# A change to a kernel

A Trainium2 kernel in Tile for eight cores. Each change is traced through the code before it is run; then its result is given, and at the end why.

## The reference

~~~python
import numpy as np
import jax
import jax.numpy as jnp
def _softmax(x, axis=-1):
    return jax.nn.softmax(x, axis=axis)
def _gelu(x):
    return jax.nn.gelu(x, approximate=True)
def _silu(x):
    return jax.nn.silu(x)
def _sigmoid(x):
    return jax.nn.sigmoid(x)
def _layernorm(x, axis=-1, eps=1e-05):
    m = jnp.mean(x, axis=axis, keepdims=True)
    v = jnp.var(x, axis=axis, keepdims=True)
    return (x - m) / jnp.sqrt(v + eps)
def _scatter_add(tgt, idx, src, axis=0):
    return tgt.at[idx].add(src)
def _segment_sum(src, seg, n):
    return jax.ops.segment_sum(src, seg, n)
kernel_name = 'mk_adj_resnorm_d2_adj_r2_215f1f'
def setup_float32(seed: int=0):
    np.random.seed(seed)
    _w = jnp.asarray
    def _rec_inputs():
        import jax
        import jax.numpy as jnp
        _gk = jax.random.key(0)
        x = -0.000929 + 1 * jax.random.normal(jax.random.fold_in(_gk, 1), (4096, 128), jnp.float32)
        _w = (1.0 + jnp.arange(4096, dtype=jnp.float32)) ** (-0.5)
        _w = _w / _w.mean()
        _pij = jnp.clip(0.000488281 * _w[:, None] * _w[None, :], 0.0, 1.0)
        _a = jax.random.uniform(jax.random.fold_in(_gk, 2), (4096, 4096)) < _pij
        _a = jnp.logical_or(_a, jnp.eye(4096, dtype=bool))
        _af = _a.astype(jnp.float32)
        adj = _af
        return (x, adj)
    x, adj = _rec_inputs()
    def _L0_gnn_setup():
        import jax, jax.numpy as jnp
        import numpy as np
        N = 4096
        D = 128
        EDGE_P = 0.005
        key = jax.random.key(0)
        kx, ka, kb = jax.random.split(key, 3)
        x = jax.random.normal(kx, (N, D), dtype=jnp.float32)
        adj = (jax.random.uniform(ka, (N, N)) < EDGE_P).astype(jnp.float32)
        adj = jnp.maximum(adj, jnp.eye(N, dtype=jnp.float32))
        beta = jax.random.uniform(kb, (1,), dtype=jnp.float32)
        return {'x': x, 'adj': adj, 'beta': beta}
    _L0_gnn_all = _L0_gnn_setup()
    _L0_gnn_in = {k: v for k, v in _L0_gnn_all.items() if k in ('beta',)}
    del _L0_gnn_all
    def _L1_gnn_setup():
        import jax, jax.numpy as jnp
        import numpy as np
        N = 5000
        IN_C = 128
        OUT_C = 128
        key = jax.random.key(0)
        k1, k2, k3 = jax.random.split(key, 3)
        x = jax.random.normal(k1, (N, IN_C), dtype=jnp.float32)
        edge_index = jax.random.uniform(k2, (N, N), dtype=jnp.float32)
        limit = float(np.sqrt(6.0 / (IN_C + OUT_C)))
        weight = jax.random.uniform(k3, (IN_C, OUT_C), dtype=jnp.float32, minval=-limit, maxval=limit)
        return {'x': x, 'edge_index': edge_index, 'weight': weight}
    _L1_gnn_all = _L1_gnn_setup()
    _L1_gnn_in = {k: v for k, v in _L1_gnn_all.items() if k in ('weight',)}
    del _L1_gnn_all
    return {'x': x, 'adj': adj, 'L0_gnn_beta': _L0_gnn_in['beta'], 'L1_gnn_weight': _L1_gnn_in['weight']}
def reference_float32(x, adj, L0_gnn_beta, L1_gnn_weight):
    import jax
    import jax.numpy as jnp
    def _L0_gnn_ref(x, adj, beta):
        import jax, jax.numpy as jnp
        import numpy as np
        N = 4096
        D = 128
        EDGE_P = 0.005
        norm2 = jnp.linalg.norm(x, axis=1, keepdims=True)
        cos = beta[0] * (x @ x.T) / (norm2 @ norm2.T + 1e-07)
        masked = cos + (1.0 - adj) * -1000000000.0
        P = jax.nn.softmax(masked, axis=1)
        return P @ x
    def _L1_gnn_ref(x, edge_index, weight):
        import jax, jax.numpy as jnp
        import numpy as np
        N = 5000
        IN_C = 128
        OUT_C = 128
        support = jnp.matmul(x, weight)
        output = jnp.matmul(edge_index, support)
        return output
    x = _layernorm(x + _L0_gnn_ref(x, adj, L0_gnn_beta), axis=-1)
    x = _layernorm(x + _L1_gnn_ref(x, adj, L1_gnn_weight), axis=-1)
    return x
_drawn_inputs = setup_float32
def setup_float32(seed=0):
    import zlib
    import numpy as np
    out = dict(_drawn_inputs(seed))
    spreads = {}
    factors = {}
    for name, (base, spread) in spreads.items():
        noise = np.random.default_rng([zlib.crc32(name.encode()), seed]).standard_normal(out[name].shape)
        drawn = base * np.exp(spread * noise) if base else spread * noise
        out[name] = jnp.asarray(drawn.astype(out[name].dtype))
    for name, factor in factors.items():
        out[name] = (out[name] * factor).astype(out[name].dtype)
    return out
def setup_inputs():
    return {k: jnp.asarray(v).astype(jnp.bfloat16) for k, v in setup_float32(0).items()}
def reference(**inputs):
    out = reference_float32(**{k: v.astype(jnp.float32) for k, v in inputs.items()})
    return jax.tree.map(lambda v: v.astype(jnp.bfloat16), out)
~~~

## The kernel

This version passes the check below.

~~~python
from contextlib import ExitStack
from concourse import bass, mybir
from concourse.libnrt import PhysicalAddress, get_dma_mask_from_physical, logical_to_physical_core_id
from concourse.masks import make_identity
N, D, NC, P = 4096, 128, 8, 128
R = N // NC
NB = R // P
NT = N // P
BETA_FAR = 0x4181
F32 = mybir.dt.float32
BF = mybir.dt.bfloat16
ALU = mybir.AluOpType
ACT = mybir.ActivationFunctionType
ENG = mybir.EngineType
AX = mybir.AxisListType.X
def physical(arm, logical):
    core = logical_to_physical_core_id(logical, arm.node_id_4, trn_type="TRN2")
    return PhysicalAddress.from_phys(core, node_id=arm.node_id_4)
def engines_to(src, dst):
    return get_dma_mask_from_physical(src.phys, dst.phys)
def input_shard_spec():
    mesh = ("core_a", "core_b", "hbm")
    return {"x": (mesh, None), "adj": (mesh, None)}
def true_max_attention(tc, work, ps_s, ps_t, ident, x_aug, x_own, adjT, beta_t, keep):
    nc = tc.nc
    xs = work.tile([P, NT, D], BF, name="sl_xs", tag="sl_xs", bufs=1)
    xrT = work.tile([P, N], BF, name="sl_xrT", tag="sl_xrT", bufs=1)
    njb = work.tile([P, N], F32, name="sl_njb", tag="sl_njb", bufs=1)
    lg = work.tile([P, N], F32, name="sl_lg", tag="sl_lg", bufs=1)
    eb = work.tile([P, N], BF, name="sl_eb", tag="sl_eb", bufs=1)
    ownT = work.tile([P, P], BF, name="sl_ownT", tag="sl_ownT", bufs=1)
    ones = work.tile([P, P], F32, name="sl_ones", tag="sl_ones", bufs=1)
    betaf = work.tile([P, 1], F32, name="sl_beta", tag="sl_beta", bufs=1)
    length = work.tile([P, 1], F32, name="sl_len", tag="sl_len", bufs=1)
    ss = work.tile([P, 1], F32, name="sl_ss", tag="sl_ss", bufs=1)
    sq = work.tile([P, D], F32, name="sl_sq", tag="sl_sq", bufs=1)
    dg = work.tile([P, P], F32, name="sl_dg", tag="sl_dg", bufs=1)
    dn = work.tile([P, R], F32, name="sl_dn", tag="sl_dn", bufs=1)
    mk = work.tile([P, R], F32, name="sl_mk", tag="sl_mk", bufs=1)
    et = work.tile([P, P], BF, name="sl_et", tag="sl_et", bufs=1)
    acc = work.tile([P, D], F32, name="sl_acc", tag="sl_acc", bufs=1)
    pt = ps_t.tile([P, NB, P], BF, name="sl_pt", tag="pt")
    pf = ps_t.tile([P, P], F32, name="sl_pf", tag="pt")
    ps = ps_s.tile([P, R], F32, name="sl_s", tag="s")
    nc.vector.tensor_copy(betaf[:], beta_t[:])
    nc.vector.memset(ones[:], 1.0)
    nc.vector.tensor_copy(xs[:].rearrange("p (c b) d -> p b c d", b=NB), x_aug[:, :, :, 0:D])
    def rows(tile, k, n=D):
        return tile[:, bass.ds(k, 1), 0:n].rearrange("p a d -> p (a d)")
    def measure(src):
        nc.vector.tensor_mul(sq[:], src, src)
        nc.vector.reduce_sum(ss[:], sq[:], axis=AX)
        nc.vector.tensor_scalar_add(ss[:], ss[:], 1e-30)
        nc.scalar.activation(ss[:], ss[:], ACT.Ln)
        nc.scalar.activation(length[:], ss[:], ACT.Exp, scale=0.5)
    def turned(dst, src):
        nc.tensor.transpose(pt[:, 0, :], src, ident[:])
        nc.vector.tensor_copy(dst, pt[:, 0, :])
    with tc.For_i(0, NT) as t:
        measure(rows(xs, t))
        turned(xrT[:, bass.ds(t * P, P)], rows(xs, t))
        nc.vector.tensor_scalar_mul(dg[:], ident[:], length[:])
        nc.tensor.matmul(pf[:], lhsT=ones[:], rhs=dg[:], start=True, stop=True)
        nc.vector.tensor_copy(njb[:, bass.ds(t * P, P)], pf[:])
    with tc.For_i(0, NB) as b:
        measure(rows(x_own, b))
        turned(ownT[:], rows(x_own, b))
        with tc.For_i(0, NC) as c:
            q = bass.ds(c * R, R)
            nc.tensor.matmul(ps[:], lhsT=ownT[:], rhs=xrT[:, q], start=True, stop=True)
            nc.vector.tensor_scalar(
                out=dn[:], in0=njb[:, q], scalar1=length[:], scalar2=1e-7, op0=ALU.mult, op1=ALU.add
            )
            nc.vector.reciprocal(dn[:], dn[:])
            nc.vector.scalar_tensor_tensor(
                out=lg[:, q], in0=ps[:], scalar=betaf[:], in1=dn[:], op0=ALU.mult, op1=ALU.mult
            )
            for k in range(NB):
                src = adjT[:, bass.ds(c * NB + k, 1), bass.ds(b * P, P)].rearrange("p a d -> p (a d)")
                nc.tensor.transpose(pt[:, k, :], src, ident[:])
            nc.vector.tensor_scalar(
                out=mk[:], in0=pt[:].rearrange("p a b -> p (a b)"), scalar1=1.0, scalar2=1e9,
                op0=ALU.subtract, op1=ALU.mult,
            )
            nc.vector.tensor_add(lg[:, q], lg[:, q], mk[:])
        nc.vector.reduce_max(ss[:], lg[:], axis=AX)
        nc.vector.tensor_scalar_mul(ss[:], ss[:], -1.0)
        nc.scalar.activation(eb[:], lg[:], ACT.Exp, bias=ss[:], scale=1.0, accum_out=length[:])
        nc.vector.reciprocal(length[:], length[:])
        nc.vector.memset(acc[:], 0.0)
        with tc.For_i(0, NT) as t:
            turned(et[:], eb[:, bass.ds(t * P, P)])
            nc.tensor.matmul(pf[:], lhsT=et[:], rhs=rows(xs, t), start=True, stop=True)
            nc.vector.tensor_add(acc[:], acc[:], pf[:])
        nc.vector.scalar_tensor_tensor(
            out=rows(x_own, b), in0=acc[:], scalar=length[:], in1=rows(x_own, b), op0=ALU.mult, op1=ALU.add
        )
    nc.vector.memset(keep[:], 0.0)
    nc.vector.memset(x_aug[:, :, :, D : D + 1], 2.0**100)
def kernel(tc, ins, outs):
    nc = tc.nc
    x, adj, beta, w = ins["x"], ins["adj"], ins["L0_gnn_beta"], ins["L1_gnn_weight"]
    out = outs[0]
    groups = [list(range(NC))]
    with ExitStack() as st:
        const = st.enter_context(tc.sbuf_pool(name="const", bufs=1))
        big = st.enter_context(tc.sbuf_pool(name="big", bufs=1))
        work = st.enter_context(tc.sbuf_pool(name="work", bufs=2))
        small = st.enter_context(tc.sbuf_pool(name="small", bufs=4))
        dram = st.enter_context(tc.tile_pool(name="dram", bufs=1, space=bass.MemoryType.DRAM))
        ps_s = st.enter_context(tc.psum_pool(name="ps_s", bufs=2))
        ps_u = st.enter_context(tc.psum_pool(name="ps_u", bufs=1))
        ps_t = st.enter_context(tc.psum_pool(name="ps_t", bufs=2))
        st.enter_context(
            tc.manual_schedule(engines={ENG.PE, ENG.Activation, ENG.DVE, ENG.Pool, ENG.SP})
        )
        nc.scalar.preload_act_table_set("natural_log_exp_and_others")
        x_aug = big.tile([P, NB, NC, 130], BF, name="x_aug")
        adjT = big.tile([P, NT, R], BF, name="adjT")
        x_own = big.tile([P, NB, 130], BF, name="x_own")
        beta_t = const.tile([P, 1], BF, name="beta_t")
        w_t = const.tile([P, D], BF, name="w_t")
        nc.sync.dma_start(out=x_own[:, :, 0:D], in_=x[:, :].rearrange("(b p) d -> p b d", p=P))
        nc.sync.dma_start(out=beta_t[:], in_=beta[None, :].to_broadcast([P, 1]))
        nc.sync.dma_start(out=w_t[:], in_=w[:, :])
        junk = const.tile([P, 512], BF, name="junk")
        nc.vector.memset(junk[:], 0.0)
        eps7 = const.tile([P, 1], F32, name="eps7")
        nc.gpsimd.memset(eps7[:], 1e-7)
        eps5 = const.tile([P, 1], F32, name="eps5")
        nc.gpsimd.memset(eps5[:], 1e-5)
        keep = const.tile([P, 1], F32, name="keep")
        nc.gpsimd.memset(keep[:], 1.0)
        nc.gpsimd.memset(x_own[:, :, D:130], 1.0)
        ident = const.tile([P, P], BF, name="ident")
        make_identity(nc, ident[:])
        ss = const.tile([P, NB], F32, name="ss")
        ro = const.tile([P, NB], F32, name="ro")
        r_all = const.tile([P, NC, NB], F32, name="r_all")
        sqo = work.tile([P, NB, D], BF, name="sqo", tag="sqo", bufs=1)
        sqa = work.tile([P, NB, D], BF, name="sqa", tag="sqa", bufs=1)
        xno = big.tile([P, NB, D], BF, name="xno")
        xn = [big.tile([P, NB, D], BF, name=f"xn{c}") for c in range(NC)]
        def rsqrt(out_ap, in_ap, eps, nm, n):
            ln = small.tile([P, n], F32, name=f"ln{nm}", tag=f"ln{n}")
            nc.scalar.activation(ln[:], in_ap, ACT.Ln, bias=eps[:], scale=1.0)
            nc.scalar.activation(out_ap, ln[:], ACT.Exp, scale=-0.5)
        with tc.collective(replica_groups=groups, shared_outs=[x_aug[:], r_all[:]], sems=NB + 1) as c0:
            def spread_x(b):
                return c0.remote_dma_broadcast_einops(
                    x_aug[:, b], x_own[:, b], remote_sem=c0.sems[b], repeat="R p f -> S p R f"
                )
            got = [spread_x(0), spread_x(1)]
            bits = nc.values_load(beta.bitcast(mybir.dt.uint16)[None, :])
            warm = ps_s.tile([P, 2, R], F32, name="warm", tag="s")
            for k in range(7):
                nc.tensor.matmul(warm[:, 0, :], lhsT=junk[:, 0:P], rhs=junk[:], start=True, stop=True)
            nc.vector.tensor_mul(sqo[:, 0:2, :], x_own[:, 0:2, 0:D], x_own[:, 0:2, 0:D])
            nc.vector.tensor_reduce(ss[:, 0:2], sqo[:, 0:2, :], axis=AX, op=ALU.add)
            for b in range(2, NB):
                nc.scalar.activation(sqa[:, b, :], x_own[:, b, 0:D], ACT.Square, accum_out=ss[:, b : b + 1])
            rsqrt(ro[:], ss[:], eps7, "own", NB)
            inc0 = c0.remote_dma_broadcast_einops(r_all[:], ro[:], remote_sem=c0.sems[NB], repeat="R p f -> S p R f")
            got += [spread_x(2), spread_x(3)]
            for b in (0, 1):
                nc.vector.tensor_scalar_mul(xno[:, b, :], x_own[:, b, 0:D], ro[:, b : b + 1])
            for b in (2, 3):
                nc.scalar.activation(xno[:, b, :], x_own[:, b, 0:D], ACT.Copy, scale=ro[:, b : b + 1])
            c0.wait_inc(c0.sems[NB], inc0, acquire=[r_all[:]])
            for b in range(NB):
                c0.wait_inc(c0.sems[b], got[b], acquire=[x_aug[:, b]])
        for h in range(2):
            for q in range(2):
                nc.sync.dma_start_transpose(
                    out=adjT[:, 16 * q : 16 * q + 16, 256 * h : 256 * h + 256],
                    in_=adj[256 * h : 256 * h + 256, 2048 * q : 2048 * q + 2048],
                )
        with tc.If((bits & 0x7FFF) >= BETA_FAR, preferred_fallthrough_block=True):
            true_max_attention(tc, work, ps_s, ps_t, ident, x_aug, x_own, adjT, beta_t, keep)
        betaf = const.tile([P, 1], F32, name="betaf")
        negbias = const.tile([P, 1], F32, name="negbias")
        xT = [big.tile([P, NB, P], BF, name=f"xT{c}") for c in range(NC)]
        xiT = const.tile([P, R], BF, name="xiT")
        pto = ps_t.tile([P, NB, P], BF, name="pto", tag="pt")
        def quad(g):
            return (slice(2 * g, 2 * g + 2), slice(0, 2)) if g < 2 else (slice(0, NB), slice(g, g + 1))
        def tiles(g):
            bs, cs = quad(g)
            return [(b, c) for b in range(bs.start, bs.stop) for c in range(cs.start, cs.stop)]
        def by_quad(ap, g):
            return ap.rearrange("p (b c) d -> p b c d", c=2 if g < 2 else 1)
        def scale(g, eng):
            bs, cs = quad(g)
            nb, ncc = bs.stop - bs.start, cs.stop - cs.start
            eng.tensor_tensor(
                out=by_quad(xn[g][:], g), in0=x_aug[:, bs, cs, 0:D],
                in1=r_all[:, cs, bs].rearrange("p c b -> p b c").unsqueeze(3).to_broadcast([P, nb, ncc, D]),
                op=ALU.mult,
            )
        pt = {}
        def turn_x(c):
            pt[c] = ps_t.tile([P, NB, P], BF, name=f"pt{c}", tag="pt")
            for b in range(NB):
                nc.tensor.transpose(pt[c][:, b, :], xn[c][:, b, :], ident[:])
        def take_x(c):
            nc.vector.tensor_copy(xT[c][:], pt[c][:])
        nc.vector.tensor_mul(betaf[:], beta_t[:], keep[:])
        nc.vector.scalar_tensor_tensor(
            out=negbias[:], in0=betaf[:], scalar=-1.0, in1=betaf[:], op0=ALU.mult, op1=ALU.min
        )
        for b in range(NB):
            nc.tensor.transpose(pto[:, b, :], xno[:, b, :], ident[:])
        nc.scalar.activation(xiT[:], pto[:].rearrange("p a b -> p (a b)"), ACT.Copy, scale=betaf[:])
        scale(0, nc.vector)
        turn_x(0)
        take_x(0)
        warm2 = ps_s.tile([P, 2, R], F32, name="warm2", tag="s")
        for k in range(2):
            nc.tensor.matmul(warm2[:, 0, :], lhsT=junk[:, 0:P], rhs=junk[:], start=True, stop=True)
        E, s_t = {}, {}
        def scores(n):
            h, c = n // NC, n % NC
            s_t[n] = ps_s.tile([P, NB, 2 * P], F32, name=f"s{n}", tag="s")
            for b in range(NB):
                nc.tensor.matmul(
                    s_t[n][:, b, :], lhsT=xT[c][:, b, :], rhs=xiT[:, h * 256 : h * 256 + 256], start=True, stop=True
                )
        def expo(n):
            E[n] = work.tile([P, NB, 2 * P], BF, name=f"e{n}", tag="e", bufs=10)
            nc.scalar.activation(E[n][:], s_t[n][:], ACT.Exp, bias=negbias[:], scale=1.0)
        def mask(n, eng=nc.vector):
            h, g = n // NC, n % NC
            bs, cs = quad(g)
            of = adjT[:].rearrange("p (c b) i -> p b c i", b=NB)[:, bs, cs, h * 256 : h * 256 + 256]
            v = by_quad(E[n][:], g)
            eng.tensor_mul(v, v, of)
        u = {}
        def sums(b):
            return u[b // 2][:, b, :] if b < 2 else u[b - 1][:]
        def values(n, k):
            h, g = n // NC, n % NC
            for t, (b, c) in enumerate(tiles(g)):
                nc.tensor.matmul(
                    sums(2 * h + k), lhsT=E[n][:, t, k * P : (k + 1) * P], rhs=x_aug[:, b, c, 0 : D + 1],
                    start=(g == 0 and t == 0 and (h == 1 or k == 0)), stop=(g == NC - 1 and t == NB - 1),
                    skip_group_check=True,
                )
        y_bf = [big.tile([P, D], BF, name=f"y_bf{b}") for b in range(NB)]
        y_all = [big.tile([P, NC, D], BF, name=f"y_all{b}") for b in range(NB)]
        z_bf = [big.tile([P, D], BF, name=f"z_bf{i}") for i in range(NB)]
        z_all = [dram.tile([NC, P, D], BF, name=f"z_all{i}", addr_space="Local") for i in range(NB)]
        def moments(h_ap, nm):
            stats = small.tile([P, 6], F32, name=f"st{nm}", tag="st")
            nc.vector.bn_stats(out=stats[:], in_=h_ap)
            mv = small.tile([P, 2], F32, name=f"mv{nm}", tag="mv")
            nc.vector.bn_aggr(out=mv[:], in_=stats[:])
            return mv
        def inv_std(mv, nm):
            rs = small.tile([P, 1], F32, name=f"rs{nm}", tag="rs")
            rsqrt(rs[:], mv[:, 1:2], eps5, nm, 1)
            return rs
        hm, mv, rd, rs, st6, lnv = {}, {}, {}, {}, {}, {}
        def divide(b):
            rd[b] = small.tile([P, 1], F32, name=f"rd{b}", tag="rd")
            nc.vector.reciprocal(rd[b][:], sums(b)[:, D : D + 1])
        def residual(b):
            hm[b] = work.tile([P, D], F32, name=f"h{b}", tag="h")
            nc.vector.scalar_tensor_tensor(
                out=hm[b][:], in0=sums(b)[:, 0:D], scalar=rd[b][:], in1=x_own[:, b, 0:D], op0=ALU.mult, op1=ALU.add,
            )
        def stats(b):
            st6[b] = small.tile([P, 6], F32, name=f"sta{b}", tag="st")
            nc.vector.bn_stats(out=st6[b][:], in_=hm[b][:])
        def aggregate(b):
            mv[b] = small.tile([P, 2], F32, name=f"mva{b}", tag="mva")
            nc.vector.bn_aggr(out=mv[b][:], in_=st6[b][:])
        def spread(b):
            rs[b] = inv_std(mv[b], f"a{b}")
        def finish(b):
            nc.vector.tensor_scalar(
                out=y_bf[b][:], in0=hm[b][:], scalar1=mv[b][:, 0:1], scalar2=rs[b][:],
                op0=ALU.subtract, op1=ALU.mult,
            )
        def attend(a, b):
            divide(a)
            divide(b)
            residual(a)
            residual(b)
            stats(a)
            stats(b)
            aggregate(a)
            spread(a)
            aggregate(b)
            spread(b)
            finish(a)
            finish(b)
        u[0] = ps_u.tile([P, 2, D + 1], F32, name="u0", tag="u0")
        scale(1, nc.vector)
        for g in (2, 3, 5, 6, 7):
            scale(g, nc.gpsimd)
        turn_x(1)
        take_x(1)
        LAG = 6
        masked = iter(range(16))
        for n in range(16):
            scores(n)
            expo(n)
            if 0 < n < NC - 1:
                turn_x(n + 1)
                take_x(n + 1)
            if n == 1:
                scale(4, nc.vector)
            if n >= LAG:
                if n == LAG + NC:
                    u[1] = ps_u.tile([P, D + 1], F32, name="u1", tag="u1")
                    u[2] = ps_t.tile([P, D + 1], F32, name="u2", tag="pt")
                mask(n - LAG)
                values(n - LAG, 0)
                values(n - LAG, 1)
        attend(0, 1)
        for n in (10, 11, 12, 13):
            mask(n)
            values(n, 0)
            values(n, 1)
        mask(14)
        values(14, 0)
        mask(15)
        values(15, 0)
        values(14, 1)
        values(15, 1)
        attend(2, 3)
        with tc.collective(
            replica_groups=groups, shared_outs=[t[:] for t in y_all + z_all], sems=2 * NB
        ) as cc:
            inc = [
                cc.remote_dma_broadcast_einops(
                    y_all[b][:], y_bf[b][:], remote_sem=cc.sems[b], repeat="R p f -> S p R f"
                )
                for b in range(NB)
            ]
            agg = {}
            for i in range(2):
                t = ps_s.tile([P, 2, R], F32, name=f"agg{i}", tag="s")
                agg[i], agg[i + 2] = t[:, 0, 0:P], t[:, 1, 0:P]
            def l1(b, i):
                for r in range(NC):
                    nc.tensor.matmul(
                        agg[i], lhsT=y_all[b][:, r, :], rhs=adjT[:, r * NB + b, i * P : (i + 1) * P],
                        start=(b == 0 and r == 0), stop=(b == NB - 1 and r == NC - 1),
                    )
            aggs = [big.tile([P, P], BF, name=f"aggs{i}") for i in range(NB)]
            o = {}
            def keep_agg(i):
                nc.scalar.copy(aggs[i][:], agg[i])
            def project(i):
                if i < 2:
                    o[i] = ps_t.tile([P, D], F32, name=f"o{i}", tag="pt")
                else:
                    o[i] = ps_u.tile([P, D], F32, name=f"o{i}", tag=f"u{i - 2}")
                nc.tensor.matmul(o[i][:], lhsT=ident[:], rhs=y_bf[i][:], start=True, stop=False)
                nc.tensor.matmul(o[i][:], lhsT=aggs[i][:], rhs=w_t[:], start=False, stop=True)
            def normalise(i):
                mo = moments(o[i][:], f"b{i}")
                ri = inv_std(mo, f"b{i}")
                nc.vector.tensor_scalar(
                    out=z_bf[i][:], in0=o[i][:], scalar1=mo[:, 0:1], scalar2=ri[:],
                    op0=ALU.subtract, op1=ALU.mult,
                )
            def wait_y(b):
                cc.wait_inc(cc.sems[b], inc[b], acquire=[y_all[b][:]])
            for b in range(2):
                wait_y(b)
                for i in range(NB):
                    l1(b, i)
            wait_y(2)
            l1(2, 0)
            l1(2, 1)
            wait_y(3)
            l1(3, 0)
            keep_agg(0)
            l1(3, 1)
            keep_agg(1)
            project(0)
            normalise(0)
            l1(2, 2)
            l1(3, 2)
            keep_agg(2)
            project(1)
            normalise(1)
            l1(2, 3)
            project(2)
            normalise(2)
            l1(3, 3)
            keep_agg(3)
            project(3)
            normalise(3)
            rows = out[:, :].rearrange("(r b p) d -> b r p d", b=NB, p=P)
            for arm in tc.SwitchCoreId([ENG.Pool, ENG.SP, ENG.Activation], n=512):
                rank = arm.logical % NC
                chip = [physical(arm, arm.logical - rank + r) for r in range(NC)]
                for i in range(NB):
                    if rank:
                        cc.remote_dma(
                            z_all[i][rank, :, :], z_bf[i][:], remote_sem=cc.sems[NB + i], pid=chip[0].pnc,
                            routing_id=chip[0].rid, dma_engine_mask=engines_to(chip[rank], chip[0]),
                        )
                    else:
                        nc.scalar.dma_start(out=rows[i, 0, :, :], in_=z_bf[i][:])
                if rank == 0:
                    for i in range(NB):
                        total = sum(engines_to(c, chip[0]).bit_count() for c in chip[1:])
                        cc.wait_inc(cc.sems[NB + i], total, acquire=[z_all[i][:, :, :]])
                        nc.sync.dma_start(
                            out=rows[i, 1:NC, :, :].rearrange("r (s q) d -> s r (q d)", s=16),
                            in_=z_all[i][1:NC, :, :].rearrange("r (s q) d -> s r (q d)", s=16),
                        )
~~~

## The check

Each version is built for the chip and then run in the instruction-level simulator with its race detector on. The run must end, and the outputs must be finite and agree with the reference within bounds. A version can fail by a data race, a semaphore race, a deadlock, NaN or inf, wrong values, a read of memory that it has not written, or a refusal by the build. The simulator fills memory that was never written with NaN and refuses most reads of bytes that still belong to an earlier tile. Tile gives a tile its slot at its first write; tiles of one tag take their slots in the order in which the code first writes them, while other ready work may be reordered; a deadlock over slots is found when the kernel is built. The race detector takes semaphore waits and drains, with what follows from them, as order. Queue order serves between TensorE's matmuls and transposes, except in the row-tile case below; on another engine it does not order a compute instruction's write after an earlier compute instruction's read, whatever the distance. It also counts as data races, when nothing orders them, two engines on one PSUM bank and 32-partition quadrant, reads included; two matmuls from different row tiles of one tiling mode into one bank and quadrant; and two Pool instructions in which different Q7 cores both read or both write the same 16 partitions, the cores being counted from each operand's start partition. A wait on an engine's compute instruction covers its earlier compute instructions. Most reads of SBUF or PSUM bytes last written under another tensor's name are refused, padding included.

## Change 1, to the kernel above

~~~diff
--- before.py
+++ after.py
@@ -300,26 +300,42 @@
             scale(g, nc.gpsimd)
         turn_x(1)
         take_x(1)
+        turn_x(2)
         LAG = 6
-        masked = iter(range(16))
         for n in range(16):
             scores(n)
             expo(n)
-            if 0 < n < NC - 1:
-                turn_x(n + 1)
-                take_x(n + 1)
+            if n + 3 < NC:
+                turn_x(n + 3)
+            if n + 2 < NC:
+                take_x(n + 2)
             if n == 1:
                 scale(4, nc.vector)
             if n >= LAG:
                 if n == LAG + NC:
                     u[1] = ps_u.tile([P, D + 1], F32, name="u1", tag="u1")
                     u[2] = ps_t.tile([P, D + 1], F32, name="u2", tag="pt")
+                    mask(10, nc.gpsimd)
                 mask(n - LAG)
                 values(n - LAG, 0)
                 values(n - LAG, 1)
-        attend(0, 1)
+            if n == LAG + NC:
+                for b in (0, 1):
+                    divide(b)
+                for b in (0, 1):
+                    residual(b)
+                for b in (0, 1):
+                    stats(b)
+                for b in (0, 1):
+                    aggregate(b)
+        spread(0)
+        spread(1)
         for n in (10, 11, 12, 13):
-            mask(n)
+            if n != 10:
+                mask(n)
+            if n == 11:
+                finish(0)
+                finish(1)
             values(n, 0)
             values(n, 1)
         mask(14)
~~~

### Trace

1. Hunk by hunk; there is one hunk with several edits.
 - `turn_x(2)` is added before the loop: PE writes `pt2` (pool `ps_t`, tag "pt", 2 slots) and reads `xn[2]`.
 - `masked = iter(range(16))` is removed.
 - In the loop, `turn_x(n + 1)`/`take_x(n + 1)` become `turn_x(n + 3)` for n+3<8 and `take_x(n + 2)` for n+2<8. They touch `xn[c]`, tag "pt" and `xT[c]`.
 - `mask(10, nc.gpsimd)` is added at n=14: Pool, `E[10]`, `adjT`.
 - `attend(0, 1)` is split up: `divide`, `residual`, `stats`, `aggregate` at n=14, `spread` after the loop, `finish` at n=11 of the tail. They touch tags "rd", "h", "st", "mva", "rs", "ln1".
 - The tail skips `mask(10)` on DVE.

2. `masked`: its only printed appearance is the removed definition, so nothing uses it. Closed.

3. Slots of tag "pt", 2 buffers, in first-write order: `pto` A, `pt0` B, `pt1` A, `pt2` B, `pt3` A, `pt4` B, `pt5` A, `pt6` B, `pt7` A, `u2` B. Could a turn wait for a take that comes later on its own chain?
 - `turn_x(2)` needs B from `pt0`, freed by `take_x(0)`, which is before it.
 - n=0: `turn_x(3)` needs A from `pt1`, freed by `take_x(1)` before the loop; then `take_x(2)`.
 - n=1: `turn_x(4)` needs B from `pt2`, freed by `take_x(2)` at n=0; then `take_x(3)`.
 - n=4: `turn_x(7)` needs A from `pt5`, freed by `take_x(5)` at n=3; then `take_x(6)`.
 - n=5: only `take_x(7)`, since 5+2=7.
 - n=14: `u2` needs B from `pt6`, taken at n=4.
 Each slot is released by a copy written earlier, so no slot cycle arises.

4. `xT` readers: `scores(n)` reads `xT[c]` with c = n % 8. `xT[0]` and `xT[1]` are taken before the loop, `xT[2]` at n=0, `xT[3]` at n=1, `xT[7]` at n=5. `scores(7)` comes at n=7. All are written in time, provided the turned data exist.

5. Who writes `xn[c]` before `turn_x(c)` reads it? The reading line is `nc.tensor.transpose(pt[c][:, b, :], xn[c][:, b, :], ident[:])`. The writer is `scale(g, eng)`, `out=by_quad(xn[g][:], g)`.
 - `xn[0]`: `scale(0, nc.vector)`, before.
 - `xn[1]`: `scale(1, nc.vector)`, before `turn_x(1)`.
 - `xn[2]`, `xn[3]`, `xn[5]`, `xn[6]`, `xn[7]`: `for g in (2, 3, 5, 6, 7): scale(g, nc.gpsimd)`, before the loop.
 - `xn[4]`: absent from that tuple. Its only writer is `if n == 1: scale(4, nc.vector)`.

6. Trip n=1 in written order: `scores(1)`; `expo(1)`; `if n + 3 < NC: turn_x(n + 3)`, with 4 < 8, so `turn_x(4)`; `if n + 2 < NC: take_x(3)`; and only then `if n == 1: scale(4, nc.vector)`. So four transposes read `xn[4]` one statement group ahead of the instruction that fills it. In the old loop `turn_x(4)` came at n=3, two trips after the scale.

7. Could anything still put the scale first? Dependencies are recorded from the traced order of accesses: at the transposes there is no earlier write of `xn[4]`, so no read-after-write edge exists. The later scale becomes a write after a read, which makes DVE wait for PE, the wrong way round. The schedule is also manual for PE and DVE through `tc.manual_schedule(engines={ENG.PE, ..., ENG.DVE, ...})`. Nothing in the lines moves the scale forward.

8. Could other bytes stand in? `xn` is `[big.tile([P, NB, D], BF, name=f"xn{c}") for c in range(NC)]`. No printed line other than `scale(4, ...)` writes `xn[4]`; `true_max_attention` is not given it and sits in the untaken branch or writes its own tiles. The tile gets its slot only at its first write, so at the time of the read it has no written content under that name. The finding: all four blocks of `xn[4]` are read unwritten. This is a read of memory never written, on every schedule. If run on, NaN fill would go into `xT[4]` and the scores of n=4 and n=12.

9. Remaining places: `mask(10, nc.gpsimd)`. Operands are `E[10]` (bf16, SBUF) and `adjT` (SBUF), so the Trainium skill's PSUM page, which forbids GpSimd any PSUM operand, is not violated. `E[10]` is written by `expo(10)` at n=10; tag "e" has 10 slots, so `e10` reuses that of `e0`, last read by `values(0, ...)` at n=6. The next tile in that slot would be `e20`, which does not exist. `values(10, ...)` in the tail reads after the Pool mask in traced order, giving a semaphore. The tail guard `if n != 10` keeps the mask from being applied twice.

10. Early attend of blocks 0 and 1. At n=14, `sums(0)` and `sums(1)` lie in `u0`; their last matmuls come from `values(7, 0)` and `values(7, 1)` at n=13, with `stop` at g=7. `values(8, ...)` at n=14 writes `u1` and `u2`, other banks: PSUM padding gives each of these tiles a bank of its own. So DVE reads of `u0` do not meet PE writes there.

11. Tags: "h" has 2 slots, h0 and h1, read last by `finish(0)` and `finish(1)` at tail n=11; `residual(2)` comes in `attend(2, 3)` after that. "rd", "st", "mva", "rs" have 4 slots, and two are used per pair. `spread(0)` and `spread(1)` read `mv`, written at n=14. `finish` reads `rs`, written before. No fault here.

12. Weighing: the only fault is the use of `xn[4]` by `turn_x(4)` ahead of `scale(4, nc.vector)`, and it is certain. NaN would be a later consequence, and a refusal at build over the missing slot is a lesser possibility. The forecast is a read of memory that was never written.

Verdict before the run: it reads memory that it has not written, or goes out of bounds (chance of passing: 3 in 100).

### Result

The version produced NaN or inf.

~~~text
concourse.bass_interp.WorkerFailure: Worker process crashed during simulation: 2 (exit code 1), 3 (exit code 1), 4 (exit code 1), 5 (exit code 1), 6 (exit code 1), 7 (exit code 1), 8 (exit code 1)
Worker 2 raised bass_rust.NonfiniteError: pt4_402 has 65536 nan elements, 100%
(The other workers' errors are in this exception's `raised`, and on stderr.)
~~~

## Trying a fix

Steps 5 to 8 found this fault. `pt4` holds 128 x 4 x 128 = 65536 elements, all NaN, matching all four transposes of the unwritten `xn[4]`. The repair must put `scale(4, nc.vector)` before `turn_x(4)`; trip 0 keeps the earlier turns.

~~~diff
--- before.py
+++ after.py
@@ -310,5 +310,5 @@
             if n + 2 < NC:
                 take_x(n + 2)
-            if n == 1:
+            if n == 0:
                 scale(4, nc.vector)
             if n >= LAG:
~~~

The scale of tile 4 now follows `take_x(2)` in trip 0, and `turn_x(4)` in trip 1 reads written bytes behind a real dependency. The added DVE place waits on nothing later: `x_aug` and `r_all` are already there. The slots of tag "pt" keep their order. The Pool mask of `E[10]` and the early reads of `u0` remain as possible hidden faults, but their orders hold as traced. Chance of passing: 90 in 100.

The patched version passed the check.

The pass confirms that `scale(4, nc.vector)` in trip 0 closes the fault; no chip ran it. It cures the fault by supplying the missing write before the read. It keeps the longer prefetch, the Pool mask and the early statistics. All it gives up is the place of that scale, which now stands ahead of `take_x(3)` in DVE's order. Trip 1 ahead of `turn_x(4)`, or beside `scale(1, nc.vector)`, would serve too.

## Why change 1 failed

The rule comes from the check: a tile's bytes must be written before they are read, and memory that was never written holds NaN in the simulator. In the original kernel `turn_x(n + 1)` reached block 4 at n=3, two trips after its scale, and that distance protected the read.

On a chip this would do harm too: `xT[4]` would be copied from transposes of whatever SBUF held, and `scores(4)` and `scores(12)` would use it. That follows from the code; not run.

The trace in hindsight. The trace found the real cause, but the outcome differs: the forecast was a read of unwritten memory, whereas the message reports NaN. Steps 5 and 6 decided it.

Step 12, "NaN would be a later consequence": false; the read itself drew no refusal, and NaN is the first fault the message reports. Step 8 said NaN would go into `xT[4]`; the message catches it one step sooner, at the transpose output.

The slot rotation of step 3 holds, though its list of tag "pt" leaves out `sl_pt` and `sl_pf`, which the If block writes before `pto`, and `o0` and `o1` after `u2`. The Pool mask of step 9 and the early statistics of steps 10 and 11 recount correctly. The patched version keeps those lines and passed, so the simulator found no fault in them. Step 8 is inexact in saying that `true_max_attention` writes its own tiles: it also writes `x_own`, `keep` and a column of `x_aug`. None of these is `xn[4]`, so its finding stands. Step 2 overlooks that the reference has a variable named `masked` too; no other line of the kernel uses the name, so its removal still changes nothing.

To carry over. When a software pipeline's prefetch distance is raised, recompute for every index the trip where its input is produced, especially one scheduled by its own `if n == k`, and check the position within that trip too. Here a read traced before its tile's only write showed up as NaN in the simulator.
